# Second layernorm's mean and variance for the first six chunks moved from VectorE to ScalarE accumulators

A Trainium2 kernel in raw Bass, reviewed for correctness before it was run.

## The reference

~~~python
import numpy as np
import jax
import jax.numpy as jnp
def _softmax(x, axis=-1):
    return jax.nn.softmax(x, axis=axis)
def _gelu(x):
    return jax.nn.gelu(x, approximate=True)
def _silu(x):
    return jax.nn.silu(x)
def _sigmoid(x):
    return jax.nn.sigmoid(x)
def _layernorm(x, axis=-1, eps=1e-05):
    m = jnp.mean(x, axis=axis, keepdims=True)
    v = jnp.var(x, axis=axis, keepdims=True)
    return (x - m) / jnp.sqrt(v + eps)
def _scatter_add(tgt, idx, src, axis=0):
    return tgt.at[idx].add(src)
def _segment_sum(src, seg, n):
    return jax.ops.segment_sum(src, seg, n)
kernel_name = 'mk_seq_postln_d1_jaxref_r4_d491ce'
def setup_inputs(seed: int=0):
    np.random.seed(seed)
    _w = jnp.asarray
    def _L0_attn_setup():
        import jax, jax.numpy as jnp
        import numpy as np
        from math import sqrt
        D, H, B, L = (256, 16, 2, 512)
        DK = D // H
        def linear(x, w, b):
            return x @ w.T + b
        def conv1d(x, w, b, padding, groups=1):
            y = jax.lax.conv_general_dilated(x, w, window_strides=(1,), padding=(padding,), dimension_numbers=('NCH', 'OIH', 'NCH'), feature_group_count=groups)
            return y + b[None, :, None]
        key = jax.random.key(seed)
        ks = jax.random.split(key, 26)
        def n(k, shape, s=0.02):
            return jax.random.normal(k, shape, jnp.float32) * s
        return {'x': jax.random.normal(ks[0], (B, L, D), jnp.float32), 'Wq_w': n(ks[1], (D, D)), 'Wq_b': n(ks[2], (D,)), 'Wk_w': n(ks[3], (D, D)), 'Wk_b': n(ks[4], (D,)), 'Wv_w': n(ks[5], (D, D)), 'Wv_b': n(ks[6], (D,)), 'convq_w': n(ks[7], (D, D, 3)), 'convq_b': n(ks[8], (D,)), 'convk_w': n(ks[9], (D, D, 3)), 'convk_b': n(ks[10], (D,)), 'qproj_w': n(ks[11], (D, 2 * D)), 'qproj_b': n(ks[12], (D,)), 'kproj_w': n(ks[13], (D, 2 * D)), 'kproj_b': n(ks[14], (D,)), 'tau1_w': n(ks[15], (2 * D, 1, 3)), 'tau1_b': n(ks[16], (2 * D,)), 'tau2_w': n(ks[17], (H, 2 * D, 1)), 'tau2_b': n(ks[18], (H,)), 'del1_w': n(ks[19], (2 * D, 1, 3)), 'del1_b': n(ks[20], (2 * D,)), 'del2_w': n(ks[21], (H, 2 * D, 1)), 'del2_b': n(ks[22], (H,)), 'out_w': n(ks[23], (D, D)), 'out_b': n(ks[24], (D,))}
    _L0_attn_in = _L0_attn_setup()
    def _L0_ffn_setup():
        import jax, jax.numpy as jnp
        import numpy as np
        BLOCK = 32
        BETA = 4.0
        RANGE_SCALE = 0.5
        FP4_MAX = 6.0
        TINY = 1e-30
        def _fp4_round(a):
            e = jnp.clip(jnp.floor(jnp.log2(jnp.maximum(a, TINY))), 0.0, 2.0)
            step = jnp.exp2(e - 1.0)
            return jnp.round(a / step) * step
        def mxfp4_pseudo_quant(x, delta, block_size=BLOCK, beta=BETA, range_scale=RANGE_SCALE):
            shp = x.shape
            xb = x.reshape(-1, block_size)
            amax = jnp.max(jnp.abs(xb), axis=-1, keepdims=True)
            e = jnp.floor(jnp.log2(jnp.maximum(amax, TINY)))
            scale = jnp.where(amax > 0, jnp.exp2(e - 2.0), 1.0)
            d = range_scale * jnp.tanh(beta * delta)
            scale = scale * jnp.exp2(d)
            xs = xb / scale
            q = jnp.sign(xs) * _fp4_round(jnp.clip(jnp.abs(xs), 0.0, FP4_MAX))
            y = scale * (xs + jax.lax.stop_gradient(q - xs))
            return y.reshape(shp)
        key = jax.random.key(seed)
        ks = jax.random.split(key, 5)
        B, S, D_IN, D_OUT = (4, 2048, 256, 256)
        x = jax.random.normal(ks[0], (B, S, D_IN), dtype=jnp.float32)
        weight = jax.random.normal(ks[1], (D_OUT, D_IN), dtype=jnp.float32) * 0.02
        bias = jax.random.normal(ks[2], (D_OUT,), dtype=jnp.float32) * 0.02
        delta_w = jax.random.normal(ks[3], (D_OUT, D_IN // BLOCK), dtype=jnp.float32) * 0.01
        delta_act = jax.random.normal(ks[4], (1,), dtype=jnp.float32) * 0.01
        return {'x': x, 'weight': weight, 'bias': bias, 'delta_w': delta_w, 'delta_act': delta_act}
    _L0_ffn_in = _L0_ffn_setup()
    _d = {'L0_attn_x': _L0_attn_in['x'], 'L0_attn_Wq_w': _L0_attn_in['Wq_w'], 'L0_attn_Wq_b': _L0_attn_in['Wq_b'], 'L0_attn_Wk_w': _L0_attn_in['Wk_w'], 'L0_attn_Wk_b': _L0_attn_in['Wk_b'], 'L0_attn_Wv_w': _L0_attn_in['Wv_w'], 'L0_attn_Wv_b': _L0_attn_in['Wv_b'], 'L0_attn_convq_w': _L0_attn_in['convq_w'], 'L0_attn_convq_b': _L0_attn_in['convq_b'], 'L0_attn_convk_w': _L0_attn_in['convk_w'], 'L0_attn_convk_b': _L0_attn_in['convk_b'], 'L0_attn_qproj_w': _L0_attn_in['qproj_w'], 'L0_attn_qproj_b': _L0_attn_in['qproj_b'], 'L0_attn_kproj_w': _L0_attn_in['kproj_w'], 'L0_attn_kproj_b': _L0_attn_in['kproj_b'], 'L0_attn_tau1_w': _L0_attn_in['tau1_w'], 'L0_attn_tau1_b': _L0_attn_in['tau1_b'], 'L0_attn_tau2_w': _L0_attn_in['tau2_w'], 'L0_attn_tau2_b': _L0_attn_in['tau2_b'], 'L0_attn_del1_w': _L0_attn_in['del1_w'], 'L0_attn_del1_b': _L0_attn_in['del1_b'], 'L0_attn_del2_w': _L0_attn_in['del2_w'], 'L0_attn_del2_b': _L0_attn_in['del2_b'], 'L0_attn_out_w': _L0_attn_in['out_w'], 'L0_attn_out_b': _L0_attn_in['out_b'], 'L0_ffn_weight': _L0_ffn_in['weight'], 'L0_ffn_bias': _L0_ffn_in['bias'], 'L0_ffn_delta_w': _L0_ffn_in['delta_w'], 'L0_ffn_delta_act': _L0_ffn_in['delta_act']}
    _x0 = _d['L0_attn_x']
    _d['L0_attn_x'] = jax.random.normal(jax.random.fold_in(jax.random.key(seed), 1), (2, 2048, 256), dtype=_x0.dtype)
    del _x0
    return _d
def reference(L0_attn_x, L0_attn_Wq_w, L0_attn_Wq_b, L0_attn_Wk_w, L0_attn_Wk_b, L0_attn_Wv_w, L0_attn_Wv_b, L0_attn_convq_w, L0_attn_convq_b, L0_attn_convk_w, L0_attn_convk_b, L0_attn_qproj_w, L0_attn_qproj_b, L0_attn_kproj_w, L0_attn_kproj_b, L0_attn_tau1_w, L0_attn_tau1_b, L0_attn_tau2_w, L0_attn_tau2_b, L0_attn_del1_w, L0_attn_del1_b, L0_attn_del2_w, L0_attn_del2_b, L0_attn_out_w, L0_attn_out_b, L0_ffn_weight, L0_ffn_bias, L0_ffn_delta_w, L0_ffn_delta_act):
    def _L0_attn_ref(x, Wq_w, Wq_b, Wk_w, Wk_b, Wv_w, Wv_b, convq_w, convq_b, convk_w, convk_b, qproj_w, qproj_b, kproj_w, kproj_b, tau1_w, tau1_b, tau2_w, tau2_b, del1_w, del1_b, del2_w, del2_b, out_w, out_b):
        import jax, jax.numpy as jnp
        import numpy as np
        from math import sqrt
        D, H, B, L = (256, 16, 2, 512)
        DK = D // H
        def linear(x, w, b):
            return x @ w.T + b
        def conv1d(x, w, b, padding, groups=1):
            y = jax.lax.conv_general_dilated(x, w, window_strides=(1,), padding=(padding,), dimension_numbers=('NCH', 'OIH', 'NCH'), feature_group_count=groups)
            return y + b[None, :, None]
        b_, l_, _ = x.shape
        q_in = linear(x, Wq_w, Wq_b).transpose(0, 2, 1)
        Q3 = conv1d(q_in, convq_w, convq_b, (1, 1))
        Q_cat = jnp.concatenate([q_in, Q3], axis=1).transpose(0, 2, 1)
        Q = linear(Q_cat, qproj_w, qproj_b).reshape(b_, l_, H, DK).transpose(0, 2, 1, 3)
        k_in = linear(x, Wk_w, Wk_b).transpose(0, 2, 1)
        K3 = conv1d(k_in, convk_w, convk_b, (1, 1))
        K_cat = jnp.concatenate([k_in, K3], axis=1).transpose(0, 2, 1)
        K = linear(K_cat, kproj_w, kproj_b).reshape(b_, l_, H, DK).transpose(0, 2, 1, 3)
        V = linear(x, Wv_w, Wv_b).reshape(b_, l_, H, DK).transpose(0, 2, 1, 3)
        x_conv = x.transpose(0, 2, 1)
        tau = jax.nn.sigmoid(conv1d(jax.nn.gelu(conv1d(x_conv, tau1_w, tau1_b, (1, 1), groups=D), approximate=False), tau2_w, tau2_b, (0, 0)))
        delta = jax.nn.sigmoid(conv1d(jax.nn.gelu(conv1d(x_conv, del1_w, del1_b, (1, 1), groups=D), approximate=False), del2_w, del2_b, (0, 0)))
        scores = jnp.einsum('bhqd,bhkd->bhqk', Q, K) / sqrt(DK)
        scores = scores * tau[..., None] + delta[:, :, None, :]
        attn = jax.nn.softmax(scores, axis=-1)
        out = jnp.einsum('bhqk,bhkd->bhqd', attn, V)
        out = out.transpose(0, 2, 1, 3).reshape(b_, l_, D)
        return linear(out, out_w, out_b)
    def _L0_ffn_ref(x, weight, bias, delta_w, delta_act):
        import jax, jax.numpy as jnp
        import numpy as np
        BLOCK = 32
        BETA = 4.0
        RANGE_SCALE = 0.5
        FP4_MAX = 6.0
        TINY = 1e-30
        def _fp4_round(a):
            e = jnp.clip(jnp.floor(jnp.log2(jnp.maximum(a, TINY))), 0.0, 2.0)
            step = jnp.exp2(e - 1.0)
            return jnp.round(a / step) * step
        def mxfp4_pseudo_quant(x, delta, block_size=BLOCK, beta=BETA, range_scale=RANGE_SCALE):
            shp = x.shape
            xb = x.reshape(-1, block_size)
            amax = jnp.max(jnp.abs(xb), axis=-1, keepdims=True)
            e = jnp.floor(jnp.log2(jnp.maximum(amax, TINY)))
            scale = jnp.where(amax > 0, jnp.exp2(e - 2.0), 1.0)
            d = range_scale * jnp.tanh(beta * delta)
            scale = scale * jnp.exp2(d)
            xs = xb / scale
            q = jnp.sign(xs) * _fp4_round(jnp.clip(jnp.abs(xs), 0.0, FP4_MAX))
            y = scale * (xs + jax.lax.stop_gradient(q - xs))
            return y.reshape(shp)
        x_q = mxfp4_pseudo_quant(x, delta_act)
        w_q = mxfp4_pseudo_quant(weight, delta_w.reshape(-1, 1))
        return jnp.einsum('bsd,od->bso', x_q, w_q) + bias
    x = L0_attn_x
    x = _layernorm(x + _L0_attn_ref(x, L0_attn_Wq_w, L0_attn_Wq_b, L0_attn_Wk_w, L0_attn_Wk_b, L0_attn_Wv_w, L0_attn_Wv_b, L0_attn_convq_w, L0_attn_convq_b, L0_attn_convk_w, L0_attn_convk_b, L0_attn_qproj_w, L0_attn_qproj_b, L0_attn_kproj_w, L0_attn_kproj_b, L0_attn_tau1_w, L0_attn_tau1_b, L0_attn_tau2_w, L0_attn_tau2_b, L0_attn_del1_w, L0_attn_del1_b, L0_attn_del2_w, L0_attn_del2_b, L0_attn_out_w, L0_attn_out_b), axis=-1)
    x = _layernorm(x + _L0_ffn_ref(x, L0_ffn_weight, L0_ffn_bias, L0_ffn_delta_w, L0_ffn_delta_act), axis=-1)
    return x
_drawn_inputs = setup_inputs
def setup_inputs(seed=0):
    import zlib
    import numpy as np
    out = dict(_drawn_inputs(seed))
    spreads = {}
    factors = {'L0_attn_Wq_w': 8.0,
     'L0_attn_Wq_b': 8.0,
     'L0_attn_Wk_w': 8.0,
     'L0_attn_Wk_b': 64.0,
     'L0_attn_Wv_w': 8.0,
     'L0_attn_Wv_b': 4.495,
     'L0_attn_convq_w': 8.0,
     'L0_attn_convq_b': 8.0,
     'L0_attn_convk_w': 8.0,
     'L0_attn_convk_b': 200.0,
     'L0_attn_qproj_w': 8.0,
     'L0_attn_qproj_b': 8.0,
     'L0_attn_kproj_w': 8.0,
     'L0_attn_kproj_b': 200.0,
     'L0_attn_tau1_w': 25.328,
     'L0_attn_tau1_b': 32.247,
     'L0_attn_tau2_w': 22.442,
     'L0_attn_tau2_b': 63.369,
     'L0_attn_del1_w': 47.131,
     'L0_attn_del1_b': 64.0,
     'L0_attn_del2_w': 46.813,
     'L0_attn_del2_b': 200.0,
     'L0_attn_out_w': 4.512,
     'L0_ffn_bias': 2.919,
     'L0_ffn_delta_w': 3.943,
     'L0_attn_out_b': 5.136}
    for name, (base, spread) in spreads.items():
        noise = np.random.default_rng([zlib.crc32(name.encode()), seed]).standard_normal(out[name].shape)
        drawn = base * np.exp(spread * noise) if base else spread * noise
        out[name] = jnp.asarray(drawn.astype(out[name].dtype))
    for name, factor in factors.items():
        out[name] = (out[name] * factor).astype(out[name].dtype)
    return out
~~~

## The kernel before

This version passed the check below.

Parts that the change does not touch are left out, as marked.

~~~python
from contextlib import ExitStack
import concourse.bass as bass
from concourse import mybir
F32 = mybir.dt.float32
I32 = mybir.dt.int32
F32R = mybir.dt.float32r
BF16 = mybir.dt.bfloat16
ALU = mybir.AluOpType
ACT = mybir.ActivationFunctionType
AX = mybir.AxisListType
P = 128
NB, L, D = 2, 2048, 256
H, DK = 16, 16
CT = D // P
TAPS = 3
LP = L + TAPS - 1
CH = 512
NQ = L // CH
NCHUNK = NB * NQ
TT = CH // P
HG = 4
NG = NB * H // HG
NIT = NG * NQ
KT = L // P
HALF = P // 2
HH = HG // 2
K_PARTS = (0, 0, 1)
Q_PARTS = (0, 1, 0)
TERMS = len(K_PARTS)
ROW_AUG = TERMS * DK
ROW_MAX = ROW_AUG + 2
K_S = ROW_MAX
K_ST = ROW_MAX + 2
VW = DK + 1
ZW = 64
BLOCK = 32
NBLK = D // BLOCK
EPS = 1e-5
TINY = 1e-30
LN2 = 0.6931471805599453
ROOT_START = float(0x5F3759DF)
NEWTON = 3
EXPONENT = 0x7F800000
THREE = ((0, 0), (0, 1), (1, 0))
GROUP_DMAS = 2 * (TERMS + HH * TERMS + 1)
# ... lines 46 to 76 left out
def layer_kernel(nc, t, out):
    dram = lambda name, shape, dt: nc.dram_tensor(name, shape, dt, kind="Internal").ap()
# ... lines 79 to 85 left out
    with ExitStack() as top:
        def sb(ctx, name, shape, dt=F32):
            return ctx.enter_context(nc.sbuf_tensor(name, shape, dt))
        def sem(name):
            return top.enter_context(nc.semaphore(name))
        ps = top.enter_context(nc.psum_tensor("ps", [P, 8, CH], F32))
# ... lines 92 to 118 left out
        UNITS = HH * TT * NQ
        LEAD = 14
        DEFER = 2
        W_AT, FT_AT = (22, 0), (25, UNITS // 2)
        O_AT = {(28 + n, 8 * a + 5): ("o", n, a) for n in range(3) for a in range(TT)}
# ... lines 124 to 131 left out
        FOLD_AHEAD = LEAD // 4
        FOLD_ORDER = [(qt, jh) for qt in range(TT) for jh in range(HH)]
        o_at = {u[1:]: s for s, (j, u) in enumerate(items) if (j, u) in [(k[0], v) for k, v in O_AT.items()]}
        SLOTS = 2 * KT
# ... lines 136 to 143 left out
        ROWS_INC = 16 * 2 * (P // BLOCK)
# ... lines 145 to 178 left out
        def fold(pool, j, n):
# ... lines 180 to 186 left out
            for r, parts in rows:
                nc.gpsimd.tensor_scalar(nm[:, r:r + 1], mn[:, r:r + 1], parts[:, 3:4], -1.0, ALU.max, ALU.mult).then_inc(nm_max, 1)
        def split_max(pool, j):
            pool.wait_ge(nm_max, 2 * len(FOLD_ORDER) * (j + 1))
# ... lines 191 to 234 left out
        W_CONV, W_PROJ = 2 * CT * TAPS * D, 2 * 2 * CT * D
# ... lines 236 to 257 left out
        N_DW = 8
        v_bank = lambda n, v: 5 if (n, v) == (0, 1) else 2
        TD_BANK = 3
        COMBOS = [(k, c, r) for r in range(2) for c in range(CT) for k in range(2)]
        PAIR_AT = lambda *places: [2 * int(p in places) for p in range(15)]
        PRE_STEP = {2: PAIR_AT(10, 14)} | {n: PAIR_AT(6, 10, 14) for n in range(3, 7)} | {7: PAIR_AT(0, 2, 4, 6, 8, 10, 12, 14)}
        DVE_PLACES = ((0, 1, 2), (3, 4, 5), (6,), (7, 8, 9), (10,), (11, 12, 13), (14,))
# ... lines 265 to 269 left out
        MAX_FROM = PRE - PRE_STEP[NCHUNK - 1][-1]
# ... lines 271 to 281 left out
        with nc.Block() as block:
# ... lines 283 to 331 left out
            def _(pool):
                nc.gpsimd.memset(ident_f[:], 0.0).then_inc(ident_ready, 1)
                nc.gpsimd.memset(eps_col[:], EPS).then_inc(ident_ready, 1)
                pool.wait_ge(ident_ready, 2)
                nc.gpsimd.affine_select(out=ident_f[:], in_=ident_f[:], compare_op=ALU.not_equal, fill=1.0, base=0,
# ... lines 337 to 364 left out
            def _(act):
# ... lines 366 to 373 left out
                act.wait_ge(fd_loaded, 32)
                nc.scalar.activation(fd[:], fd[:], ACT.Tanh, scale=4.0).then_inc(fd_tanh, 1)
                nc.scalar.activation(da[:], da[:], ACT.Tanh, scale=4.0).then_inc(fd_tanh, 1)
                act.wait_ge(fd_tanh, 2)
                nc.scalar.activation(fd[:], fd[:], ACT.Exp, scale=0.5 * LN2).then_inc(fd_exp, 1)
                nc.scalar.activation(act_factor[:], da[:], ACT.Exp, scale=0.5 * LN2).then_inc(fd_exp, 1)
                def split_high(n):
                    act.wait_ge(x_loaded[n % 2], 16 * (n // 2 + 1))
                    if n >= 2:
                        act.wait_ge(q_full, CT * (n - 1))
                    nc.scalar.activation(x_p[:, n % 2, 0], x_c[:, n % 2], ACT.Copy).then_inc(x_high, 1)
                def middle(n, js):
                    act.wait_ge(x_loaded[n % 2], 16 * (n // 2 + 1))
                    for j in js:
                        k, c, r = COMBOS[j]
                        nc.scalar.activation(hid[:, k, c, r], x_c[:, n % 2, c, 1:1 + CH],
                                             ACT.Identity, bias=dw_b[:, k, c, r:r + 1], scale=dw_w[:, k, c, r, 1:2]).then_inc(mid_ready, 1)
                def gelu(n):
                    for j, (k, c, r) in enumerate(COMBOS):
# ... lines 393 to 408 left out
                for n in range(NCHUNK):
                    act.wait_ge(td_full, n + 1)
                    if n > 0:
                        act.wait_ge(td_added, n)
                    nc.scalar.activation(td_c[:], ps[64:128, TD_BANK, :], ACT.Copy).then_inc(td_copied, 1)
                    if n + 1 < NCHUNK:
                        middle(n + 1, range(4))
                    act.wait_ge(td_added, n + 1)
                    if n > 0:
                        act.wait_ge(tau_stored, 16 * n)
                        act.wait_ge(d_split, n)
                    nc.scalar.activation(td[:], td_c[:], ACT.Sigmoid, bias=pw_b[:]).then_inc(td_ready, 1)
                    if n > 0:
                        k_highs(n, 0)
# ... lines 423 to 427 left out
                    if n > 0:
                        act.wait_ge(d_stored, 16 * n)
                    nc.scalar.activation(d_sp[32:32 + H, 0], td[32:32 + H, :], ACT.Copy).then_inc(d_high, 1)
                    if n + 1 < NCHUNK:
                        split_high(n + 1)
                        gelu(n + 1)
                    for o in range(CT):
                        act.wait_ge(q_evac, CT * n + o + 1)
                        if n > 0:
                            act.wait_ge(q_stored, 16 * CT * n)
                        nc.scalar.activation(q_sp[:, o, 0], qx[:, o], ACT.Copy).then_inc(q_high, 1)
                nc.scalar.activation(warm_exp[:], eps_col[:], ACT.Exp)
            @block.vector
            def _(dve):
                def tap(n, which, js):
                    for j in js:
                        k, c, r = COMBOS[j]
                        y_ = hid[:, k, c, r]
                        dve.wait_ge(mid_ready if which == 0 else tap_done, 8 * n + j + 1)
                        nc.vector.scalar_tensor_tensor(y_, x_c[:, n % 2, c, which:which + CH], dw_w[:, k, c, r, which:which + 1], y_, ALU.mult, ALU.add
                                                       ).then_inc(tap_done if which == 0 else conv_done, 1)
                def k_lows(n, o):
                    dve.wait_ge(k_high, CT * n + o + 1)
# ... lines 451 to 470 left out
                def m_split(s, order):
                    for t_ in range(TAPS):
# ... lines 473 to 479 left out
                        else:
                            nc.vector.tensor_scalar(parts[0], src, DK ** -0.5, None, ALU.mult).then_inc(m_out, 1)
                            dve.wait_ge(m_out, 2 * n + 1)
                            nc.vector.scalar_tensor_tensor(parts[1], src, DK ** -0.5, parts[0].bitcast(F32), ALU.mult, ALU.subtract).then_inc(m_out, 1)
                link = chain(dve, dve_chain)
                def side_bias_of(s, order):
# ... lines 486 to 520 left out
                def pre_max(n, place):
                    for s in (s for p in DVE_PLACES[place] for s in pre_at.get((n, p), ())):
                        j, u = items[s]
                        max_unit(dve, s)
                        if u == DEFER - 1 and j > 0:
                            rows_turn(dve, j - 1)
                for n in range(NCHUNK):
# ... lines 528 to 540 left out
                    if n > 0:
                        k_lows(n, 1)
                        v_bias(n, 0)
                    else:
                        side_bias_of(0, 1)
                        v_bias(n, 0)
# ... lines 547 to 558 left out
                    if more:
                        pre_max(n, 6)
                    else:
                        v_bias(n, 1)
            @block.tensor
            def _(pe):
# ... lines 565 to 625 left out
                for n in range(NCHUNK):
# ... lines 627 to 648 left out
                    if n + 1 < NCHUNK:
                        pointwise(n + 1)
                    else:
                        values(n, 1)
                    pre_scores(n, 14)
# ... lines 654 to 672 left out
        CD = TT * D
# ... lines 674 to 679 left out
        A_INC = 16 * (HG + CT)
        Z_SETS = ((0, NQ), (NQ, NQ + 2), (NQ + 2, NQ + 3), (NQ + 3, NCHUNK))
# ... lines 682 to 695 left out
            sp.dma_start(x_in[:, p], t["x"][n * CH:(n + 1) * CH, :].rearrange("(a p) d -> p a d", p=P)).then_inc(x_in_loaded[p], 16)
            for g in range(HG):
                i = n // NQ * (HG * NQ) + g * NQ + n % NQ
                half = slice(64 * (g % 2), 64 * (g % 2) + 64)
                src = att[i].rearrange("(h r) q -> h r q", h=HG)[:, 0:DK, :]
                sp.dma_start(a_t[p][half, g // 2, :], src).then_inc(a_loaded[p], 16)
            sp.wait_ge(z_stored[k], 16 * (Z_SETS[k][1] - Z_SETS[k][0]))
            for c in range(CT):
                src = rz_rows[n, 2 * c:2 * (c + 1)].rearrange("g h q -> (g h) q").unsqueeze(1).broadcast_to([2 * HG, DK, CH])
                sp.dma_start(r_t[p][:, c, :], src).then_inc(a_loaded[p], 16)
        with ExitStack() as s3:
            y = sb(s3, "y", [P, 2, TT, D])
            work = sb(s3, "work", [P, TT, D])
            scr = sb(s3, "scr", [P, TT, D])
            xq = sb(s3, "xq", [P, 2, TT, D], BF16)
            tiles = lambda flat: flat.rearrange("p (a d) -> p a d", a=TT)
            y_of = [y[:, 0], y[:, 1]] + [tiles(v_second[:, CD * p:CD * (p + 1)]) for p in (0, 1, 3)]
            xq_of = [xq[:, 0], xq[:, 1]] + [tiles(v_second[:, 2 * CD + CD // 2 * p:2 * CD + CD // 2 * (p + 1)].bitcast(BF16)) for p in range(2)]
            EARLY, BY_DVE = 3, 5
            xq_t = sb(s3, "xq_t", [P, 2, TT, CT, P], F32R)
            o_sb = sb(s3, "o_sb", [P, 2, TT, D])
            stats = sb(s3, "stats", [P, 2, NCHUNK, TT, 6])
            mv = sb(s3, "mv", [P, 2, NCHUNK, TT, 2])
            std = sb(s3, "std", [P, 2, NCHUNK, TT])
            rstd = sb(s3, "rstd", [P, 2, NCHUNK, TT])
            shift = sb(s3, "shift", [P, 2, NCHUNK, TT])
            small = [sb(s3, f"small{n}", [P, TT * NBLK]) for n in range(3)]
            fq_ready, chain_fw, fw_ready, chain_w = sem("fq_ready"), sem("chain_fw"), sem("fw_ready"), sem("chain_w")
            bias_cut, bias_ready, ident_cast = sem("bias_cut"), sem("bias_ready"), sem("ident_cast")
            o_full, t_full, f_full = sem("o_full"), sem("t_full"), sem("f_full")
            t_evac, xq_ready, y_ready, out_ready = sem("t_evac"), sem("xq_ready"), sem("y_ready"), sem("out_ready")
            mean = [sem(f"mean{k}") for k in range(2)]
            root = [sem(f"root{k}") for k in range(2)]
            affine = [sem(f"affine{k}") for k in range(2)]
            chain_norm = [sem(f"chain_norm{k}") for k in range(2)]
            chain_quant = sem("chain_quant")
            out_stored = [sem(f"out_stored{p}") for p in range(2)]
            tok = lambda bank0, a: ps[:, bank0 + a // 2, (a % 2) * D:(a % 2 + 1) * D]
            o_bank = lambda n: {3: 4, 4: 6, 5: 4, 6: 1, 7: 1}[n]
            t_bank = lambda n: 3 - 3 * (n % 2)
            f_bank = lambda n: 6 - 2 * (n % 2)
            w_quant = o_sb[:, 0, 0:CT]
            AHEAD = 2
            E_BUFS = 4
            ST_BUFS = 3
            v_grp = sb(s3, "v_grp", [P, KT, HG, 32])
            e = sb(s3, "e", [P, E_BUFS, HG * CH])
            y_of += [tiles(e[:, p // 2, CD * (p % 2):CD * (p % 2 + 1)]) for p in range(3)]
            cut = xq[:, 0, 0:2]
            cut_f = work[:, 0:2]
            ev = sb(s3, "ev", [P, CH])
            st_full = sem("st_full")
            e_ready = sem("e_ready")
            pv_done = sem("pv_done")
            v_ready = sem("v_ready")
            v_zero = sem("v_zero")
            att_evac = sem("att_evac")
            att_stored = sem("att_stored")
            TILES = KT * HG
            Z_AT = NIT // NB
            LAST = (NIT - 1) * KT
            PROJECT_AT = {x0 + a: (n, a) for n, x0 in ((3, LAST - 3), (4, LAST + 1), (5, LAST + 10)) for a in range(TT)}
            SPLIT = (344, 172)
            st_bank = lambda n: 1 + n % ST_BUFS
            with nc.Block() as block:
                @block.tensor
                def _(pe):
                    def block_of(dst, n, a):
                        p = n % 2
                        if n >= EARLY:
                            nc.tensor.matmul(dst, ones3[:], bias3[:, 0, 0, :], start=True, stop=False)
                            nc.tensor.matmul(dst, ident_f[:], x_in[:, p, a, :], start=False, stop=False)
                        for c in range(CT):
                            last = nc.tensor.matmul(dst, a_t[p][:, c, P * a:P * (a + 1)], wo_t[:, c, :],
                                                    start=(n < EARLY and c == 0), stop=(c == CT - 1))
                        return last
                    def loaded(n):
                        pe.wait_ge(a_norm, n + 1)
# ... lines 774 to 777 left out
                    def s_item(s):
                        j, u = items[s]
                        if isinstance(u, tuple):
# ... lines 781 to 784 left out
                            block_of(ps[:, s_bank(s), 0:D], n, a).then_inc(s_full, 1)
                            return
                        if u == "ft":
                            pe.wait_ge(s_free, s - 1)
# ... lines 789 to 792 left out
                            last.then_inc(s_full, 1)
                            return
                        s_unit(pe, s)
                    def st(n):
# ... lines 797 to 806 left out
                    def pv(x, lo, hi):
                        i, kt = x // KT, x % KT
                        if lo == 0:
                            if kt == 0 and i > 0:
                                pe.wait_ge(att_evac, i)
                            if i % NQ == 0 and kt % 4 == 0:
                                pe.wait_ge(v_ready, 4 * (i // NQ) + kt // 4 + 1)
                            pe.wait_ge(e_ready, HG * (x + 1))
                        for h in range(HG):
                            last = nc.tensor.matmul(ps[32 * h:32 * (h + 1), 0, lo:hi], v_grp[:, kt, h, :], e[:, x % E_BUFS, h * CH + lo:h * CH + hi],
                                                    start=(kt == 0 and lo == 0), stop=(kt == KT - 1 and hi == CH), skip_group_check=True)
                        if hi == CH:
                            last.then_inc(pv_done, 1)
                    def project(n, a):
                        if a == 0:
# ... lines 822 to 826 left out
                            elif n == 7:
                                pe.wait_ge(y_ready, 7)
                        last = block_of(tok(o_bank(n), a), n, a)
                        if a % 2:
                            last.then_inc(o_full, 1)
# ... lines 832 to 845 left out
                    def linear(n):
# ... lines 847 to 852 left out
                        for k in range(2):
                            nc.tensor.matmul(ps[:, f_bank(n) + k, :], ones3[:], bias3[:, 1].rearrange("p r d -> p (r d)"), start=True, stop=False, skip_group_check=True)
                            for a in (2 * k, 2 * k + 1):
                                nc.tensor.matmul(tok(f_bank(n), a), ident_f[:], y_of[n][:, a, :], start=False, stop=False, skip_group_check=True)
                        for a in range(TT):
                            if a % 2 == 0:
                                pe.wait_ge(t_evac, 2 * n + a // 2 + 1)
                            for c in range(CT):
                                for part in range(2):
                                    last = nc.tensor.matmul(tok(f_bank(n), a), xq_t[:, n % 2, a, c, :], fw_p[:, part, c, :], start=False,
                                                            stop=(c == CT - 1 and part == 1), skip_group_check=True)
                            if a % 2:
                                last.then_inc(f_full, 1)
                    issued = PRE
                    for x in range(AHEAD):
                        for jh in range(HH):
                            for half in range(2):
                                st(HG * x + HH * jh + half)
                            for _ in range(4 if x == 0 else 2):
                                unread(0, 0)
                            if jh == 1:
                                s_item(issued)
                                issued += 1
                    for i in range(NIT):
                        goal = items.index((i + 2, LEAD)) if i + 2 < NIT else len(items)
                        due = goal - issued
                        slots = SLOTS * 5 // 8 if i == NIT - 2 else SLOTS
                        first = issued
                        done, slot = HG * (KT * i + AHEAD), 0
# ... lines 882 to 887 left out
                        def unit():
                            nonlocal issued, slot
                            slot += 1
                            while issued < first + min(due, due * slot // slots):
                                s_item(issued)
                                issued += 1
                        for k in range(0, KT, 2):
                            x = KT * i + k
                            pv(x, 0, SPLIT[0])
                            unit()
                            scores(2)
                            unit()
                            scores(1)
                            pv(x, SPLIT[0], CH)
                            pv(x + 1, 0, SPLIT[1])
                            scores(1)
                            unit()
                            scores(1)
                            pv(x + 1, SPLIT[1], CH)
                            scores(1)
                            unit()
                            scores(2)
                            for tile in (x, x + 1):
                                if tile in PROJECT_AT:
                                    project(*PROJECT_AT[tile])
                    for n in range(NCHUNK):
                        transposed(n)
                        if n == 0:
                            for a in range(TT):
                                project(6, a)
                        linear(n)
                        if n == 2:
                            for a in range(TT):
                                project(7, a)
                @block.scalar
                def _(act):
                    def root_of(k, n):
                        act.wait_ge(mean[k], n + 1 if k else n + 1 - BY_DVE)
                        nc.scalar.activation(std[:, k, n], mv[:, k, n, :, 1], ACT.Sqrt, bias=eps_col[:]).then_inc(root[k], 1)
                    def norm(k, n, bank0, dst, done):
                        act.wait_ge(affine[k], n + 1 if k else n + 1 - BY_DVE)
                        for a in range(TT):
                            last = nc.scalar.activation(dst[:, a], tok(bank0, a), ACT.Identity, scale=rstd[:, k, n, a:a + 1], bias=shift[:, k, n, a:a + 1])
                        last.then_inc(done, 1)
                    def finish(n):
                        if n >= 2:
                            act.wait_ge(out_stored[n % 2], 16 * (n // 2))
                        norm(1, n, f_bank(n), o_sb[:, n % 2], out_ready)
                    def turn(n):
                        for k in range(2):
                            act.wait_ge(t_full, n + 1)
                            if n >= 2:
                                act.wait_ge(f_full, 2 * n - 2)
                            nc.scalar.activation(xq_t[:, n % 2, 2 * k:2 * k + 2].rearrange("p a c q -> p (a c q)"),
                                                 ps[:, t_bank(n), :].bitcast(BF16)[:, 2 * k * D:2 * (k + 1) * D], ACT.Copy).then_inc(t_evac, 1)
                    def evacuate(i):
                        act.wait_ge(pv_done, KT * (i + 1))
                        if i > 0:
                            act.wait_ge(att_stored, 32 * i)
                        nc.scalar.activation(ev[:], ps[:, 0, :], ACT.Copy).then_inc(att_evac, 1)
                    for x in range(NIT * KT):
                        i, kt = x // KT, x % KT
                        if x >= E_BUFS:
                            act.wait_ge(pv_done, x - E_BUFS + 1)
                        for jh in range(HH):
                            for half in range(2):
                                n = HG * x + HH * jh + half
                                h = HH * half + jh
                                act.wait_ge(st_full, n + 1)
                                nc.scalar.activation(e[:, x % E_BUFS, h * CH:(h + 1) * CH], ps[:, st_bank(n), :], ACT.Exp).then_inc(e_ready, 1)
                                if i > 0 and kt == AHEAD - 1 and jh == 0 and half == 0:
                                    evacuate(i - 1)
                    evacuate(NIT - 1)
                    turn(0)
# ... lines 962 to 986 left out
                def _(dve):
# ... lines 988 to 992 left out
                    def run_items(first, last):
                        for s in range(first, last):
                            j, u = items[s]
                            if u == "ft":
                                dve.wait_ge(s_full, s + 1)
                                dve.wait_ge(fd_exp, 2)
                                link = chain(dve, chain_fw)
                                link(nc.vector.tensor_scalar(fw[:], ps[:, s_bank(s), :].rearrange("p (i o) -> p i o", i=CT), act_factor[:], 0.25, ALU.mult, ALU.mult))
                                nc.vector.engine_nop().then_inc(s_free, 1)
                                link(high(nc.vector, fw_p[:, 0], fw[:]))
# ... lines 1003 to 1005 left out
                                n, a = u[1:]
                                dve.wait_ge(s_full, s + 1)
                                if n == 2:
                                    dve.wait_ge(v_ready, 4 * NG)
                                if a == 0:
                                    dve.wait_ge(x_biased, n + 1)
                                nc.vector.tensor_tensor(y_of[n][:, a], ps[:, s_bank(s), 0:D], x_in[:, n % 2, a], ALU.add).then_inc(s_free, 1)
                                dve.wait_ge(s_free, s + 1)
                                norm_link(0, nc.vector.bn_stats(stats[:, 0, n, a], y_of[n][:, a]))
                                continue
                            if (j, u) == (Z_AT + 3, 0):
                                z_reciprocal(dve, 0)
                            if u == 0 and j >= 2:
                                dve.wait_ge(nm_max, 2 * len(FOLD_ORDER) * (j - 1))
                            max_unit(dve, s)
                            if u == DEFER - 1:
                                rows_turn(dve, j - 1)
                    W_STEP = 6
                    w_first = items.index(W_AT)
                    cursor = [w_first]
                    run_items(MAX_FROM, w_first)
                    dve.wait_ge(ffn_loaded, 16 * 4)
                    dve.wait_ge(bias_ready, 1)
                    w_link = chain(dve, chain_w)
                    def link_and_run(instruction):
                        w_link(instruction)
                        run_items(cursor[0], cursor[0] + W_STEP)
                        cursor[0] += W_STEP
                    quantise(nc, link_and_run, w_quant, fw[:], CT, work[:, 0:CT], scr[:, 0:CT], [m[:, 0:CT * NBLK] for m in small],
                             fd[:].rearrange("p a k -> p (a k)")).then_inc(fq_ready, 1)
                    pace_step = [0]
                    def pace():
                        upto = min(cursor[0] + pace_step[0], len(items))
                        run_items(cursor[0], upto)
                        cursor[0] = upto
                    def moments(k, n):
                        for a in range(TT):
                            if k == 1:
                                if a % 2 == 0:
                                    dve.wait_ge(f_full, 2 * n + a // 2 + 1)
                                src = tok(f_bank(n), a)
                            else:
                                if a % 2 == 0:
                                    dve.wait_ge(o_full, 2 * (n - EARLY) + a // 2 + 1)
                                src = tok(o_bank(n), a)
                            last = nc.vector.bn_stats(stats[:, k, n, a], src)
                        norm_link(k, last)
                        gathered(k, n)
                    def gathered(k, n):
                        for a in range(TT):
                            last = nc.vector.bn_aggr(mv[:, k, n, a], stats[:, k, n, a])
                        if k == 1 or n >= BY_DVE:
                            last.then_inc(mean[k], 1)
                        else:
                            norm_link(k, last)
                    def scale_shift(k, n):
                        dve.wait_ge(root[k], n + 1 if k else n + 1 - BY_DVE)
                        norm_link(k, nc.vector.reciprocal(rstd[:, k, n], std[:, k, n]))
                        nc.vector.scalar_tensor_tensor(shift[:, k, n], mv[:, k, n, :, 0], -1.0, rstd[:, k, n], ALU.mult, ALU.mult).then_inc(affine[k], 1)
                    def inverse_roots(lo, hi):
                        var, r, v = std[:, 0, lo:hi], rstd[:, 0, lo:hi], shift[:, 0, lo:hi]
                        def link(instruction):
                            norm_link(0, instruction)
                            pace()
                        link(nc.vector.tensor_scalar(var, mv[:, 0, lo:hi, :, 1], EPS, None, ALU.add))
                        link(nc.vector.tensor_scalar(r.bitcast(I32), var.bitcast(I32), -0.5, ROOT_START, ALU.mult, ALU.add))
                        for _ in range(NEWTON):
                            link(nc.vector.scalar_tensor_tensor(v, r, -0.5, var, ALU.mult, ALU.mult))
                            link(nc.vector.tensor_tensor(v, v, r, ALU.mult))
                            link(nc.vector.scalar_tensor_tensor(r, v, 1.5, r, ALU.add, ALU.mult))
                        link(nc.vector.scalar_tensor_tensor(v, mv[:, 0, lo:hi, :, 0], -1.0, r, ALU.mult, ALU.mult))
                    p2, sc, rs = (m[:] for m in small)
                    blocks = lambda m: m.rearrange("p n (k e) -> p (n k) e", e=BLOCK)
                    wide = lambda m: m.unsqueeze(2).broadcast_to([P, TT * NBLK, BLOCK])
                    quant_link = chain(dve, chain_quant)
                    def link(instruction):
                        quant_link(instruction)
                        pace()
                    def scales(n):
                        dve.wait_ge(y_ready, n + 1)
                        link(nc.vector.tensor_reduce(p2, blocks(y_of[n]), AX.X, ALU.max, apply_absolute_value=True))
                        link(nc.vector.tensor_scalar(p2, p2, TINY, None, ALU.max))
                        link(nc.vector.tensor_scalar(p2.bitcast(I32), p2.bitcast(I32), EXPONENT, None, ALU.bitwise_and))
                        link(nc.vector.tensor_scalar(sc, p2, 0.25, act_factor[:], ALU.mult, ALU.mult))
                        link(nc.vector.reciprocal(rs, sc))
                        link(nc.vector.tensor_tensor(blocks(work[:]), blocks(y_of[n]), wide(rs), ALU.mult))
                    def steps(n):
                        link(nc.vector.tensor_scalar(work[:], work[:], 6.0, -6.0, ALU.min, ALU.max))
                        link(nc.vector.tensor_scalar(scr[:].bitcast(I32), work[:].bitcast(I32), EXPONENT, None, ALU.bitwise_and))
                        link(nc.vector.tensor_scalar(scr[:], scr[:], 1.0, 0.75 * 2.0**23, ALU.max, ALU.mult))
                    def lift(n):
                        link(nc.vector.tensor_tensor(work[:], work[:], scr[:], ALU.add))
                    def settle(n):
                        link(nc.vector.tensor_tensor(work[:], work[:], scr[:], ALU.subtract))
                        if n >= 4:
                            dve.wait_ge(t_full, n - 3)
                        nc.vector.tensor_tensor(blocks(xq_of[n % 4]), blocks(work[:]), wide(p2), ALU.mult).then_inc(xq_ready, 1)
                        dve.wait_ge(xq_ready, n + 1)
                    def rounds(n):
                        lift(n)
                        settle(n)
                    def normalised(n):
                        for a in range(TT):
                            src = y_of[n][:, a] if n < EARLY else tok(o_bank(n), a)
                            last = nc.vector.tensor_scalar(y_of[n][:, a], src, rstd[:, 0, n, a:a + 1], shift[:, 0, n, a:a + 1], ALU.mult, ALU.add)
                        last.then_inc(y_ready, 1)
                    run_items(cursor[0], o_at[0, TT - 1] + 1)
# ... lines 1113 to 1140 left out
                    moments(0, 4)
                    inverse_roots(EARLY, BY_DVE)
                    normalised(3)
                    normalised(4)
# ... lines 1145 to 1185 left out
                def _(pool):
# ... lines 1187 to 1205 left out
                    def normalise(n):
                        p = n % 2
                        pool.wait_ge(a_loaded[p], A_INC * (n // 2 + 1))
                        nc.gpsimd.tensor_tensor(a_t[p], a_t[p], r_t[p], ALU.mult).then_inc(a_norm, 1)
                        if n < EARLY:
                            pool.wait_ge(bo_loaded, 16)
# ... lines 1212 to 1219 left out
                    for i in range(NIT):
                        g = i // NQ
                        for c in range(4):
                            for group in (FOLD_AHEAD + 2 * c, FOLD_AHEAD + 2 * c + 1):
                                j = i + 1 + group // len(FOLD_ORDER)
                                if j < NIT:
                                    fold(pool, j, group % len(FOLD_ORDER))
                                if group == len(FOLD_ORDER) - 1 and j < NIT:
                                    split_max(pool, j)
                            if i == Z_AT + 8 and c % 2:
                                normalise(c // 2)
                            if i in (NIT - 4, NIT - 3) and c == 1:
                                normalise(i - (NIT - 4) + 2)
                            if i % NQ == NQ - 1 and i + 1 < NIT:
                                pool.wait_ge(pv_done, KT * i + 4 * (c + 1))
                                refill(g + 1, c)
# ... lines 1236 to 1240 left out
                def _(sp):
                    def att_store(i):
                        sp.wait_ge(att_evac, i + 1)
                        sp.dma_start(att[i], ev[:]).then_inc(att_stored, 16)
                        n, g = i // (HG * NQ) * NQ + i % NQ, i // NQ % HG
                        sp.dma_start(z_rows[n, g], ev[DK:P:2 * DK, :]).then_inc(att_stored, 16)
                    def out_store(n):
                        sp.wait_ge(out_ready, n + 1)
                        sp.dma_start(out[n * CH:(n + 1) * CH, :].rearrange("(a p) d -> p a d", p=P), o_sb[:, n % 2]).then_inc(out_stored[n % 2], 16)
                    def next_load(n):
                        if n - 2 < EARLY:
                            sp.wait_ge(s_free, o_at[n - 2, TT - 1] + 1)
                        else:
                            sp.wait_ge(o_full, 2 * (n - 2 - EARLY) + 2)
                        chunk_load(sp, n)
# ... lines 1256 to 1263 left out
                    for i in range(NIT):
                        g = i // NQ
                        if i % NQ == 0 and g < NG - 1:
                            sp.wait_ge(st_full, TILES * i)
                            group_load(sp, g + 1, group_loaded)
# ... lines 1269 to 1306 left out
def kernel(**inputs):
# ... lines 1308 to 1330 left out
    t = {k[3:]: nc.dram_tensor(k, v.shape, mybir.dt.from_np(v.dtype), kind="ExternalInput").ap() for k, v in arrays.items()}
    out = nc.dram_tensor("out", (NB * L, D), F32, kind="ExternalOutput").ap()
# ... lines 1333 to 1336 left out
~~~

## The change

The change takes the second layernorm's statistics for chunks 0 to 5 off the busy VectorE. ScalarE sums each token row of the FFN result in PSUM with an Identity activation and `accum_out`. It scales the sums to negated means, sums the centred squares with a Square activation, and takes the root of variance plus eps. VectorE then only forms the reciprocal and `centre * rstd`, while chunks 6 and 7 keep the `bn_stats` path. The discarded elementwise outputs go into `ev`, the attention evacuation buffer, so only three tiny tiles are added.

~~~diff
--- before.py
+++ after.py
@@ -728,8 +728,13 @@
             root = [sem(f"root{k}") for k in range(2)]
             affine = [sem(f"affine{k}") for k in range(2)]
             chain_norm = [sem(f"chain_norm{k}") for k in range(2)]
             chain_quant = sem("chain_quant")
+            BY_ACT = 6
+            total = sb(s3, "total", [P, BY_ACT, TT])
+            centre = sb(s3, "centre", [P, BY_ACT, TT])
+            square = sb(s3, "square", [P, BY_ACT, TT])
+            summed, centred, squared = sem("summed"), sem("centred"), sem("squared")
             out_stored = [sem(f"out_stored{p}") for p in range(2)]
             tok = lambda bank0, a: ps[:, bank0 + a // 2, (a % 2) * D:(a % 2 + 1) * D]
             o_bank = lambda n: {3: 4, 4: 6, 5: 4, 6: 1, 7: 1}[n]
             t_bank = lambda n: 3 - 3 * (n % 2)
@@ -920,10 +925,27 @@
                             for a in range(TT):
                                 project(7, a)
                 @block.scalar
                 def _(act):
+                    def spread_of(n):
+                        for a in range(TT):
+                            if a % 2 == 0:
+                                act.wait_ge(f_full, 2 * n + a // 2 + 1)
+                            last = nc.scalar.activation(ev[:, 0:D], tok(f_bank(n), a), ACT.Identity, accum_out=total[:, n, a:a + 1])
+                        last.then_inc(summed, 1)
+                        act.wait_ge(summed, n + 1)
+                        nc.scalar.activation(centre[:, n], total[:, n], ACT.Copy, scale=-1.0 / D).then_inc(centred, 1)
+                        act.wait_ge(centred, n + 1)
+                        for a in range(TT):
+                            last = nc.scalar.activation(ev[:, D:2 * D], tok(f_bank(n), a), ACT.Square, bias=centre[:, n, a:a + 1], accum_out=square[:, n, a:a + 1])
+                        last.then_inc(squared, 1)
+                        act.wait_ge(squared, n + 1)
+                        nc.scalar.activation(std[:, 1, n], square[:, n], ACT.Sqrt, scale=1.0 / D, bias=eps_col[:]).then_inc(root[1], 1)
                     def root_of(k, n):
-                        act.wait_ge(mean[k], n + 1 if k else n + 1 - BY_DVE)
+                        if k == 1 and n < BY_ACT:
+                            spread_of(n)
+                            return
+                        act.wait_ge(mean[k], n + 1 - BY_ACT if k else n + 1 - BY_DVE)
                         nc.scalar.activation(std[:, k, n], mv[:, k, n, :, 1], ACT.Sqrt, bias=eps_col[:]).then_inc(root[k], 1)
                     def norm(k, n, bank0, dst, done):
                         act.wait_ge(affine[k], n + 1 if k else n + 1 - BY_DVE)
                         for a in range(TT):
@@ -1038,8 +1060,10 @@
                         upto = min(cursor[0] + pace_step[0], len(items))
                         run_items(cursor[0], upto)
                         cursor[0] = upto
                     def moments(k, n):
+                        if k == 1 and n < BY_ACT:
+                            return
                         for a in range(TT):
                             if k == 1:
                                 if a % 2 == 0:
                                     dve.wait_ge(f_full, 2 * n + a // 2 + 1)
@@ -1060,8 +1084,11 @@
                             norm_link(k, last)
                     def scale_shift(k, n):
                         dve.wait_ge(root[k], n + 1 if k else n + 1 - BY_DVE)
                         norm_link(k, nc.vector.reciprocal(rstd[:, k, n], std[:, k, n]))
+                        if k == 1 and n < BY_ACT:
+                            nc.vector.tensor_tensor(shift[:, k, n], centre[:, n], rstd[:, k, n], ALU.mult).then_inc(affine[k], 1)
+                            return
                         nc.vector.scalar_tensor_tensor(shift[:, k, n], mv[:, k, n, :, 0], -1.0, rstd[:, k, n], ALU.mult, ALU.mult).then_inc(affine[k], 1)
                     def inverse_roots(lo, hi):
                         var, r, v = std[:, 0, lo:hi], rstd[:, 0, lo:hi], shift[:, 0, lo:hi]
                         def link(instruction):
~~~

## The check

The check is the build for the chip, then a run in the instruction-level simulator with its race detector on. The run must end, and the outputs must be finite and agree with the reference within bounds. The ways it can end:

A. it passes
B. a data race: two accesses to the same memory (SBUF, PSUM or DRAM) that nothing orders, a PSUM bank conflict among them
C. a semaphore race: a wait that different increments can meet, or an increment or clear that is not ordered with a wait and can change what the wait sees
D. deadlock or hang: instructions wait on each other for ever, whether the build finds the cycle, the simulator stops, or the run times out
E. NaN or inf turns up in an output or on the way
F. wrong values: finite, but they differ from the reference by more than the check allows
G. a read of memory that was never written or still holds another tile's data, or an access out of bounds
H. the build refuses the kernel: no space, an operand or instruction that the hardware rules do not allow, or a check of the builder such as low-precision accumulation
I. the chip stops the program with an error

## The review, before the run

**Discarded outputs in `ev` (riskiest).** `spread_of` writes `ev[:, 0:D]` and `ev[:, D:2 * D]`, which together are all 512 columns of `ev`. In the attention phase `ev` is filled by `evacuate(i)` and read by two DMAs in `att_store(i)`, each adding 16 to `att_stored`. `evacuate(i)` protects the reuse with `act.wait_ge(att_stored, 32 * i)`. The last such wait is 32 * 31, in `evacuate(31)`. The two DMAs of `att_store(31)` start after that and bring `att_stored` to 32 * 32 = 1024. `spread_of(0)` has no wait for 1024; its first wait is `f_full >= 1`.

An indirect order has to be looked for.
- `f_full` comes from `linear(0)`, which PE issues after `project(6)`.
- Chunk 6 reads `att[i]` for i = 18, 22, 26, 30. Only chunk 7 reads `att[31]`.
- `project(7)` stands after `linear(2)`, so PE has not consumed the store of iteration 31 when it raises `f_full` for chunk 0.
- `next_load(6)` waits for `o_full >= 4`, reached around tile 500 of 511. SP can therefore issue it before `att_store(31)`.
- `turn(0)` waits only on `t_full`.
- The one remaining path is VectorE. If it handles chunk 7's softmax sums before an `affine[0]` increment that ScalarE awaits ahead of `spread_of(0)`, the order exists. Those lines are not shown, and the shown code does not need that order.

The DMA page of the Trainium skill says that a DMA's completion semaphore is the ordering an author has. The DMAs have probably landed by the time of the write, but that is timing and not an order. A happens-before detector would report ScalarE's write against the DMA's read.

**Repeated scratch writes.** Four Identity activations write the same `ev[:, 0:D]` with no wait between them, and four Squares do the same in the other half. ScalarE is in order, so the bytes are harmless. A strict detector could still object to write after write.

**Same-engine reads after writes.** `total` is read after `act.wait_ge(summed, n + 1)`, `centre` after `centred`, and `square` after `squared`. Each semaphore rises once per chunk, on the last instruction of an in-order engine. Safe.

**Cross-engine data.** VectorE reads `std[:, 1, n]` and `centre[:, n]` after `root[1] >= n + 1`. The Sqrt that raises `root[1]` is issued after the wait on `centred`. `rstd` is chained before the multiply, and `affine[1]` rises once per chunk. Safe.

**Counts.** `mean[1]` now rises only for n = 6 and 7, and the waits `n + 1 - BY_ACT` are 1 and 2. `root[1]` still reaches n + 1 for all eight chunks. The early return in `moments` drops both the `bn_stats` and `gathered` calls. Safe.

**Deadlock.** Before the change `root_of(1, n)` already depended on `f_full` through `mean[1]`. Waiting on it directly at the same ScalarE place adds no cycle.

**PSUM.** `f_full` rises once per finished bank, and the reads for `a` in {0, 1} and {2, 3} match the two banks. ScalarE reads before its own `norm` of the same bank, so a later release by `out_ready` covers both reads. VectorE no longer reads these banks for n < 6. Safe.

**Numerics and shapes.** `centre` is -sum/256, `square` sums (x - mean)², and Sqrt takes `square`/256 + eps. `shift` is -mean * rstd, as before. This two-pass form is accurate in fp32. The `accum_out` and `bias` slices are [P, 1].

**Space.** The three tiles add 288 bytes per partition, and there are three more semaphores. SBUF looks tight, since buffers are shared widely, but this is small.

The place that deserves the least trust is the first write to `ev` in `spread_of(0)`.

A 0.34, B 0.56, C 0.01, D 0.01, E 0.01, F 0.02, G 0.01, H 0.03, I 0.01

Forecast: B

## The result

The version failed with a data race.

~~~text
RaceCondition: Single-core race (core 0)
WRITE(ev) without proper synchronization with prior op WRITE(ev) which is Activation instruction #2310, but this WRITE is only synchronized with Activation instructions through #2303.
Prior Instruction I-19601 : ACT Activation wait:S[f_full]>=1 out=[dt.float32@ev_set:[[512, 128], [1, 256]], dt.float32@total_set:[[24, 128], [1, 1]]] in=[dt.float32@ps_set+3072:[[4096, 128], [1, 256]], 0, 1, 0] func=ActivationFunctionType.Identity 
Current Instruction I-19602 : ACT Activation out=[dt.float32@ev_set:[[512, 128], [1, 256]], dt.float32@total_set+1:[[24, 128], [1, 1]]] in=[dt.float32@ps_set+3328:[[4096, 128], [1, 256]], 0, 1, 0] func=ActivationFunctionType.Identity 
~~~

## The repair

A later version passed the same check. Against the failing version:

~~~diff
--- before.py
+++ after.py
@@ -921,28 +921,30 @@
                             for a in range(TT):
                                 project(6, a)
                         linear(n)
                         if n == 2:
                             for a in range(TT):
                                 project(7, a)
                 @block.scalar
                 def _(act):
                     def spread_of(n):
+                        if n >= 2:
+                            act.wait_ge(out_stored[n % 2], 16 * (n // 2))
                         for a in range(TT):
                             if a % 2 == 0:
                                 act.wait_ge(f_full, 2 * n + a // 2 + 1)
-                            last = nc.scalar.activation(ev[:, 0:D], tok(f_bank(n), a), ACT.Identity, accum_out=total[:, n, a:a + 1])
+                            last = nc.scalar.activation(o_sb[:, n % 2, a], tok(f_bank(n), a), ACT.Identity, accum_out=total[:, n, a:a + 1])
                         last.then_inc(summed, 1)
                         act.wait_ge(summed, n + 1)
                         nc.scalar.activation(centre[:, n], total[:, n], ACT.Copy, scale=-1.0 / D).then_inc(centred, 1)
                         act.wait_ge(centred, n + 1)
                         for a in range(TT):
-                            last = nc.scalar.activation(ev[:, D:2 * D], tok(f_bank(n), a), ACT.Square, bias=centre[:, n, a:a + 1], accum_out=square[:, n, a:a + 1])
+                            last = nc.scalar.activation(o_sb[:, n % 2, a], tok(f_bank(n), a), ACT.Square, bias=centre[:, n, a:a + 1], accum_out=square[:, n, a:a + 1])
                         last.then_inc(squared, 1)
                         act.wait_ge(squared, n + 1)
                         nc.scalar.activation(std[:, 1, n], square[:, n], ACT.Sqrt, scale=1.0 / D, bias=eps_col[:]).then_inc(root[1], 1)
                     def root_of(k, n):
                         if k == 1 and n < BY_ACT:
                             spread_of(n)
                             return
                         act.wait_ge(mean[k], n + 1 - BY_ACT if k else n + 1 - BY_DVE)
                         nc.scalar.activation(std[:, k, n], mv[:, k, n, :, 1], ACT.Sqrt, bias=eps_col[:]).then_inc(root[k], 1)
~~~

## Which parts matter

Each of these was run through the same check:

- only the part of the repair at lines 930 to 930 (from `for a in range(TT):`) of the failing version: failed with a data race, as before
- only the part of the repair at lines 933 to 933 (from `last = nc.scalar.activation(ev[:, 0:D], tok(f_bank(n), a), ACT.Identit`) of the failing version: failed with a data race, as before
- only the part of the repair at lines 939 to 939 (from `last = nc.scalar.activation(ev[:, D:2 * D], tok(f_bank(n), a), ACT.Squ`) of the failing version: failed with a data race, as before
- the repair without its part at lines 930 to 930 (from `for a in range(TT):`) of the failing version: failed with a data race ("RaceCondition: Single-core race (core 0) / WRITE(o_sb) without proper synchronization with prior op READ(o_sb) that updates out_stored0 to 16, but this WRITE only waited on out_stored0 >= 0. The prior op is SDMA packets on HWDGE queue of SP (qSPDynamicHW) engines 0,1,2,3,4,5,6,7,8,9,10,11,12,13,14,15 (#700 on engine 0). / Prior Instruction I-24812 :  SP DMACopy wait:S[out_ready]>=1 out=[dt.float32@out_set:[[256, 128], [32768, 4], [1, 256]]] in=[dt.float32@o_sb_set:[[2048, 128], [256, 4], [1, 256]]] queue=qSPDynamicHW mode=Copy oob_is_err=True cce_op=AluO")
- the repair without its part at lines 933 to 933 (from `last = nc.scalar.activation(ev[:, 0:D], tok(f_bank(n), a), ACT.Identit`) of the failing version: failed with a data race, as before
- the repair without its part at lines 939 to 939 (from `last = nc.scalar.activation(ev[:, D:2 * D], tok(f_bank(n), a), ACT.Squ`) of the failing version: failed with a data race, as before

## Why

**The fault.** `spread_of` gives four activations in a row the same destination. In the first loop each trip writes `ev[:, 0:D]`:

`last = nc.scalar.activation(ev[:, 0:D], tok(f_bank(n), a), ACT.Identity, accum_out=total[:, n, a:a + 1])`

Only the last carries an increment, `last.then_inc(summed, 1)`, and the wait on `summed` stands after the loop. Nothing therefore orders the write of trip `a + 1` after the write of trip `a`. The Square loop does the same with `ev[:, D:2 * D]`.

**How the message comes about.** The prior instruction waits for `S[f_full]>=1`, which is `2 * n + a // 2 + 1` for n = 0, a = 0. It writes `total_set` at offset 0 and reads `ps` at 3072 = 6 * 512, which is `f_bank(0)` = 6. The current instruction writes `total_set+1` and reads 3328 = 3072 + 256, so it is n = 0, a = 1. For a = 1 the test `a % 2 == 0` is false, so it has no wait at all.

Both write 256 columns from the start of `ev`. The tool numbers the first as Activation instruction #2310. The second write is known to be ordered only after Activation instructions through #2303, so the pair is reported. The detector takes no credit from the two instructions sharing one engine.

**The repair.** Both loops now write `o_sb[:, n % 2, a]`.
- Within a loop the four destinations are disjoint.
- The Square that rewrites a slice stands after the waits on `summed` and `centred`.
- The `norm` that fills the same slice in `finish(n)` stands after the wait on `squared`.

The new destination brings a duty of its own, because `out_store` reads `o_sb[:, n % 2]`. In the code shown, ScalarE's wait on `out_stored[n % 2]` stood in `finish(n)`, and the statistics of chunk n run before that. The added `act.wait_ge(out_stored[n % 2], 16 * (n // 2))` repeats the same guard ahead of the first scratch write; the one in `finish(n)` stays, and chunks 6 and 7, which skip `spread_of`, still rely on it.

**What the runs decide.**
- Changing line 933 alone or line 939 alone still fails with a data race. Leaving out either of the two also fails. Within this repair, the move of each loop off its shared destination is needed.
- The wait alone fails, because it changes neither loop's destination and adds no wait between trips.
- The repair without the wait fails on a new race over `o_sb`. The tool names a DMA read that brings `out_stored0` to 16, which is the store of chunk 0. The next user of that half is n = 2, so the unordered write belongs there by count; the current instruction is not printed. The wait does not address the reported fault, but the new destination needs it.

The overlap is really removed, not hidden. The overwritten values have no reader in the code shown, so for this pair the gain is in the ordering rules and not in any result. Giving each activation its own increment and wait, with `ev` kept, should also order the writes (not run).

**The rest of the change.** No printed message names the `mean`, `root[1]` or `centre` changes. The repaired version keeps them and passes.

**Not settled.** The full texts of the runs marked "as before" are not printed, so which pair each one named is unknown. The first write, I-19601, was not reported against the attention stores that read `ev`. This suggests that some path orders those reads before it, but no printed line shows the path.

## On a chip

For the reported pair, probably only the checker objects. The PSUM page of the Trainium skill says that ScalarE's queue is strictly first in, first out, and in the code shown the only reader of `ev` is `att_store`, so the overwritten values are dead while the sums go to separate columns of `total`. No run on a chip is shown.

## The review in hindsight

The forecast of B was right, but the order of suspicion was not. The review made the DMA reads of `ev` its main case and closed with "The place that deserves the least trust is the first write to `ev` in `spread_of(0)`". The tool passed that write, I-19601, and objected to the next one.

The reported fault is the review's second item: four activations into `ev[:, 0:D]` "with no wait between them". It was set aside with "ScalarE is in order, so the bytes are harmless" and kept only as something that "A strict detector could still object to". Dead bytes settle the harm, not the check.

The code already showed the stricter convention. `spread_of` waits on ScalarE's own `summed`, `centred` and `squared`, and the activation loop in `norm` writes a different slice, `dst[:, a]`, on each trip. The a = 1 trip of the new loop has neither a wait nor a new slice. That needs no unseen line, whereas the DMA argument rested on lines that the review itself said were not shown.

## What to carry to other kernels

When an instruction is kept only for its accumulator, its throw-away output is still a write. Check that successive trips write disjoint places or are separated by a semaphore wait that proves the earlier write complete, or by an explicit drain, on the same engine too. When scratch output is moved into a buffer that a DMA reads, check that a wait for that buffer's reuse also stands ahead of the first scratch write, and keep the existing wait for paths that skip the scratch write; the run without the `out_stored` wait failed on exactly this.
